# A change to a kernel

A Trainium2 kernel in raw Bass. Each change is traced through the code before it is run; then its result is given, and at the end why.

## The inputs

The reference program's inputs, by name, type and shape:

~~~text
x: float32 [4, 256, 256]
itok_BxS_13_99985: int32 [4, 256]
ctx_2048: float32 [4, 256, 256]
L0_ffn_gate_w: float32 [8, 256]
L0_ffn_w1: float32 [8, 176, 256]
L0_ffn_w2: float32 [8, 256, 176]
L0_ffn_w3: float32 [8, 176, 256]
L0_ffn_sw1: float32 [352, 256]
L0_ffn_sw2: float32 [256, 352]
L0_ffn_sw3: float32 [352, 256]
~~~

## The kernel

This version passes the check below.

~~~python
from contextlib import ExitStack
import concourse.bass as bass
from concourse import mybir
P = 128
T, D = 1024, 256
KD = D // P
HALVES = 2
TH = T // HALVES
TT = TH // P
EA = 4
FA = 256
IDS_PER_EXPERT = 12500 // EA
EB, IB = 8, 176
SHARED = 2 * IB
SHARED_TILES = -(-SHARED // P)
ROUTED_TILES = EB * IB // P
TILES_B = SHARED_TILES + ROUTED_TILES
WCOLS = 2 * KD * P + D
EPS = 1e-5
E_FLOAT = 2.718281828459045
TILES_A = EA * FA // P
STEPS_A = HALVES * TILES_A
STEPS_B = HALVES * TILES_B
STEPS = STEPS_A + STEPS_B
LAG_A = 2
RAW = 4
TOP = 2
AT_LN1_STATS, AT_LN1_NORM, AT_LN1_TURN = 0, 2, 4
AT_LN2A_STATS, AT_LN2A_NORM, AT_LN2A_TURN, AT_GATE_A, AT_ROUTE_A = 9, 10, 12, 13, 14
B0 = STEPS_A
AT_DENSE_A = B0 + 1
AT_LN2B_STATS, AT_LN2B_NORM, AT_LN2B_TURN, AT_GATE_B, AT_ROUTE_B = B0 + 1, B0 + 2, B0 + 5, B0 + 7, B0 + 8
AT_DENSE_B = B0 + 11
AT_OUT_A = B0 + TILES_B + 1
F32 = mybir.dt.float32
F32R = mybir.dt.float32r
I32 = mybir.dt.int32
U32 = mybir.dt.uint32
ALU = mybir.AluOpType
ACT = mybir.ActivationFunctionType
AX_X = mybir.AxisListType.X
def build(nc, x, tok, ctx_t, gate_t, w_b, consts, sel, out):
    x_tiles = x.rearrange("(t p) d -> p t d", p=P)
    out_tiles = out.rearrange("(t p) d -> p t d", p=P)
    with ExitStack() as ctx:
        def sb(name, shape, dt=F32):
            return ctx.enter_context(nc.sbuf_tensor(name, shape, dt))
        def bank(name):
            return ctx.enter_context(nc.psum_tensor(name, [P, 512], F32))
        def sem(name):
            return ctx.enter_context(nc.semaphore(name))
        xt = sb("xt", [P, HALVES * TT, D])
        ids = sb("ids", [P, T])
        cst = sb("cst", [P, P + TT * EB])
        ident = cst[:, 0:P]
        iota = cst[:, P:P + TT * EB].rearrange("p (t e) -> p t e", t=TT)
        sel_r = sb("sel_r", [P, ROUTED_TILES * P], F32R)
        c_raw = sb("c_raw", [P, EA, KD * D])
        c_hi = sb("c_hi", [P, EA, KD * D], F32R)
        c_lo = sb("c_lo", [P, EA, KD * D], F32R)
        w_raw = sb("w_raw", [P, RAW, WCOLS])
        w_hi = sb("w_hi", [P, TILES_B, WCOLS], F32R)
        w_lo = sb("w_lo", [P, TILES_B, WCOLS], F32R)
        sel_raw = w_raw[:, 0:2, :].rearrange("p a n -> p (a n)")[:, 0:ROUTED_TILES * P]
        g_raw = sb("g_raw", [P, KD, EB])
        g_hl = sb("g_hl", [P, KD, 2 * EB], F32R)
        stat = sb("stat", [P, TT, 6])
        mv = sb("mv", [P, TT, 2])
        var_eps = sb("var_eps", [P, TT])
        rstd = sb("rstd", [P, TT])
        power = sb("power", [P, TT])
        base_e = sb("base_e", [P, TT, EB])
        hn = sb("hn", [P, TT, D])
        ht_hi = [sb(f"ht_hi{s}", [P, KD, T], F32R) for s in range(2)]
        ht_lo = [sb(f"ht_lo{s}", [P, KD, T], F32R) for s in range(2)]
        tm = sb("tm", [P, 2, TH])
        sg = sb("sg", [P, 2, TH])
        hb = sb("hb", [P, 2, TH])
        ids_raw = hb[:, :, :].rearrange("p a n -> p (a n)").bitcast(I32)
        h_hi = [sb(f"h_hi{s}", [P, TH], F32R) for s in range(3)]
        h_lo = [sb(f"h_lo{s}", [P, TH], F32R) for s in range(3)]
        logit = sb("logit", [P, TT, EB])
        lmax = sb("lmax", [P, TT])
        lsub = sb("lsub", [P, TT, EB])
        lexp = sb("lexp", [P, TT, EB])
        lsum = sb("lsum", [P, TT])
        lrec = sb("lrec", [P, TT])
        score = sb("score", [P, TT, EB])
        top_w = sb("top_w", [P, TT, 8])
        top_i = sb("top_i", [P, TT, 8], U32)
        top_if = sb("top_if", [P, TT, TOP])
        hit = sb("hit", [P, TOP, TT, EB])
        part = sb("part", [P, TOP, TT, EB])
        dense = sb("dense", [P, TT, EB])
        dense_hl = sb("dense_hl", [P, TT, P])
        dense_r = sb("dense_r", [P, TT, EB], F32R)
        dense_t = [sb(f"dense_t{h}", [P, TH], F32R) for h in range(HALVES)]
        work = [bank(f"work{b}") for b in range(4)]
        acc = [bank(f"acc{b}") for b in range(4)]
        x_in = [sem(f"x_in{h}") for h in range(HALVES)]
        ids_in, cst_in, sel_in, g_in = sem("ids_in"), sem("cst_in"), sem("sel_in"), sem("g_in")
        c_in = [sem(f"c_in{e}") for e in range(EA)]
        w_in = [sem(f"w_in{s}") for s in range(RAW)]
        out_done = sem("out_done")
        fills = sem("fills")
        resid = sem("resid")
        stats, moments, vars_ready = sem("stats"), sem("moments"), sem("vars_ready")
        rstds, normed = sem("rstds"), sem("normed")
        turned = sem("turned")
        ht_his, ht_los = sem("ht_his"), sem("ht_los")
        ids_step, ids_ready = sem("ids_step"), sem("ids_ready")
        c_his, c_los, w_his, w_los = sem("c_his"), sem("c_los"), sem("w_his"), sem("w_los")
        sel_ready, g_his, g_los = sem("sel_ready"), sem("g_his"), sem("g_los")
        up_a = sem("up_a")
        up_b = sem("up_b")
        spread = sem("spread")
        masked = sem("masked")
        weighted = sem("weighted")
        silus, hiddens = sem("silus"), sem("hiddens")
        hid_his, hid_los = sem("hid_his"), sem("hid_los")
        downs = sem("downs")
        gated = sem("gated")
        route = sem("route")
        shifted, exps = sem("shifted"), sem("exps")
        dense_ready, dense_turned, dense_copied = sem("dense_ready"), sem("dense_turned"), sem("dense_copied")
        summed = sem("summed")
        block = ctx.enter_context(nc.Block())
        def half_a(n):
            return n // TILES_A
        def half_b(n):
            return (n - B0) // TILES_B
        def tile_b(n):
            return (n - B0) % TILES_B
        def routed(n):
            return n >= B0 and tile_b(n) >= SHARED_TILES
        def routed_before(n):
            return sum(routed(m) for m in range(B0, n))
        def f32(ap):
            return ap.bitcast(F32)
        @block.sync
        def _(sp):
            sp.dma_start(xt[:, 0:TT, :], x_tiles[:, 0:TT, :]).then_inc(x_in[0], 16)
            sp.dma_start(c_raw[:, 0, :], ctx_t[0]).then_inc(c_in[0], 16)
            sp.dma_start(xt[:, TT:2 * TT, :], x_tiles[:, TT:2 * TT, :]).then_inc(x_in[1], 16)
            for e in range(1, EA):
                sp.dma_start(c_raw[:, e, :], ctx_t[e]).then_inc(c_in[e], 16)
            sp.dma_start(sel_raw, sel).then_inc(sel_in, 16)
            for g in range(TILES_B):
                if g == 0:
                    sp.wait_ge(sel_ready, 1)
                if g >= RAW:
                    sp.wait_ge(w_los, g - RAW + 1)
                sp.dma_start(w_raw[:, g % RAW, :], w_b[g]).then_inc(w_in[g % RAW], 16)
            for h in range(HALVES):
                for b in range(2):
                    sp.wait_ge(summed, 2 * h + b + 1)
                    sp.dma_start(out_tiles[:, TT * h + 2 * b:TT * h + 2 * b + 2, :],
                                 xt[:, TT * h + 2 * b:TT * h + 2 * b + 2, :]).then_inc(out_done, 16)
            sp.wait_ge(out_done, 16 * 2 * HALVES)
        @block.gpsimd
        def _(pool):
            pool.memset(power[:, :], -0.5).then_inc(fills, 1)
            pool.memset(base_e[:, :, :], E_FLOAT).then_inc(fills, 1)
            pool.memset(dense_hl[:, :, :], 0.0).then_inc(fills, 1)
            pool.wait_ge(fills, 3)
            def rsqrt(n):
                pool.wait_ge(vars_ready, n + 1)
                if n >= 1:
                    pool.wait_ge(normed, TT * n)
                pool.tensor_tensor(rstd[:, :], var_eps[:, :], power[:, :], ALU.pow).then_inc(rstds, 1)
            def exponent(h):
                pool.wait_ge(shifted, h + 1)
                pool.tensor_tensor(lexp[:, :, :], base_e[:, :, :], lsub[:, :, :], ALU.pow).then_inc(exps, 1)
            rsqrt(0)
            for e in range(EA):
                pool.wait_ge(c_his, e + 1)
                pool.tensor_tensor(c_lo[:, e, :], c_raw[:, e, :], f32(c_hi[:, e, :]),
                                   ALU.subtract).then_inc(c_los, 1)
            rsqrt(1)
            for g in range(TILES_B):
                pool.wait_ge(w_his, g + 1)
                pool.tensor_tensor(w_lo[:, g, :], w_raw[:, g % RAW, :], f32(w_hi[:, g, :]),
                                   ALU.subtract).then_inc(w_los, 1)
                if g == AT_LN2A_STATS - 1:
                    rsqrt(2)
            exponent(0)
            rsqrt(3)
            exponent(1)
        @block.scalar
        def _(act):
            act.dma_start(cst[:, :], consts).then_inc(cst_in, 16)
            act.dma_start(ids_raw, tok.partition_broadcast(P)).then_inc(ids_in, 16)
            act.dma_start(g_raw[:, :, :], gate_t).then_inc(g_in, 16)
            nc.scalar.preload_act_table(ACT.Silu)
            def ctx_hi(e):
                act.wait_ge(c_in[e], 16)
                act.activation(c_hi[:, e, :], c_raw[:, e, :], ACT.Copy).then_inc(c_his, 1)
            def turn_hi(n, k, src):
                s, h = n // 2, n % 2
                act.wait_ge(turned, KD * n + k + 1)
                act.activation(ht_hi[s][:, k, TH * h:TH * h + TH], src[:, :], ACT.Copy).then_inc(ht_his, 1)
            def dense_copy(h):
                act.wait_ge(dense_turned, h + 1)
                act.activation(dense_t[h][:, :], work[3][:, :], ACT.Copy).then_inc(dense_copied, 1)
            ctx_hi(0)
            for k in range(KD):
                turn_hi(0, k, work[2 + k])
            for e in range(1, EA):
                ctx_hi(e)
            act.wait_ge(sel_in, 16)
            act.activation(sel_r[:, :], sel_raw, ACT.Copy).then_inc(sel_ready, 1)
            for n in range(STEPS):
                if n < B0:
                    act.wait_ge(masked, n + 1)
                    src = tm[:, n % 2, :]
                else:
                    act.wait_ge(up_a, n + 1)
                    src = work[0][:, :]
                if n >= 2:
                    act.wait_ge(hiddens, n - 1)
                act.activation(sg[:, n % 2, :], src, ACT.Silu).then_inc(silus, 1)
                act.wait_ge(hiddens, n + 1)
                if n >= 3:
                    act.wait_ge(downs, n - 2)
                act.activation(h_hi[n % 3][:, :], hb[:, n % 2, :], ACT.Copy).then_inc(hid_his, 1)
                if 1 <= n <= TILES_B:
                    g = n - 1
                    act.wait_ge(w_in[g % RAW], 16 * (g // RAW + 1))
                    act.activation(w_hi[:, g, :], w_raw[:, g % RAW, :], ACT.Copy).then_inc(w_his, 1)
                if n == AT_LN1_TURN:
                    for k in range(KD):
                        turn_hi(1, k, work[2 + k])
                if n == AT_LN2A_TURN:
                    for k in range(KD):
                        turn_hi(2, k, work[2 + k])
                for k in range(KD):
                    if n == AT_LN2B_TURN + k:
                        turn_hi(3, k, work[3])
                if n == AT_DENSE_A:
                    dense_copy(0)
                if n == AT_DENSE_B:
                    dense_copy(1)
        @block.vector
        def _(dve):
            def norm_stats(n):
                h = n % 2
                if n < 2:
                    dve.wait_ge(x_in[h], 16)
                else:
                    dve.wait_ge(downs, TILES_A * (h + 1))
                    for b in range(2):
                        rows = xt[:, TT * h + 2 * b:TT * h + 2 * b + 2, :].rearrange("p t d -> p (t d)")
                        dve.tensor_tensor(rows, acc[2 * h + b][:, :], rows, ALU.add).then_inc(resid, 1)
                    dve.wait_ge(resid, 2 * (h + 1))
                for t in range(TT):
                    dve.bn_stats(stat[:, t, :], xt[:, TT * h + t, :]).then_inc(stats, 1)
                for t in range(TT):
                    dve.wait_ge(stats, TT * n + t + 1)
                    dve.bn_aggr(mv[:, t, :], stat[:, t, :]).then_inc(moments, 1)
                dve.wait_ge(moments, TT * (n + 1))
                dve.tensor_scalar(var_eps[:, :], mv[:, :, 1], EPS, None, ALU.add).then_inc(vars_ready, 1)
            def norm_apply(n):
                h = n % 2
                dve.wait_ge(rstds, n + 1)
                if n >= 1:
                    dve.wait_ge(turned, KD * n)
                for t in range(TT):
                    dve.tensor_scalar(hn[:, t, :], xt[:, TT * h + t, :], mv[:, t, 0:1], rstd[:, t:t + 1],
                                      ALU.subtract, ALU.mult).then_inc(normed, 1)
            def turn_lo(n, k, src):
                s, h = n // 2, n % 2
                dve.wait_ge(ht_his, KD * n + k + 1)
                dve.tensor_tensor(ht_lo[s][:, k, TH * h:TH * h + TH], src[:, :],
                                  f32(ht_hi[s][:, k, TH * h:TH * h + TH]), ALU.subtract).then_inc(ht_los, 1)
            def expert_ids(h):
                cols = slice(TH * h, TH * h + TH)
                if h == 0:
                    dve.wait_ge(ids_in, 16)
                dve.tensor_scalar(ids[:, cols], ids_raw[:, cols], float(IDS_PER_EXPERT), None,
                                  ALU.is_ge).then_inc(ids_step, 1)
                for e in range(2, EA):
                    dve.wait_ge(ids_step, (EA - 1) * h + e - 1)
                    dve.scalar_tensor_tensor(out=ids[:, cols], in0=ids_raw[:, cols],
                                             scalar=float(e * IDS_PER_EXPERT), in1=ids[:, cols],
                                             op0=ALU.is_ge, op1=ALU.add).then_inc(ids_step, 1)
            LINKS = 15
            def link(h, i, ins):
                ins.then_inc(route, 1)
                dve.wait_ge(route, LINKS * h + i + 1)
            def bc(ap):
                return ap.unsqueeze(2).broadcast_to([P, TT, EB])
            def route_logits(h):
                dve.wait_ge(gated, h + 1)
                if h >= 1:
                    dve.wait_ge(exps, h)
                link(h, 0, dve.tensor_reduce(
                    logit[:, :, :], work[3][:, 0:TT * 2 * EB].rearrange("p (t s e) -> p t e s", t=TT, s=2),
                    AX_X, ALU.add))
                link(h, 1, dve.tensor_reduce(lmax[:, :], logit[:, :, :], AX_X, ALU.max))
                dve.tensor_tensor(lsub[:, :, :], logit[:, :, :], bc(lmax[:, :]),
                                  ALU.subtract).then_inc(shifted, 1)
            def route_weights(h):
                dve.wait_ge(exps, h + 1)
                link(h, 2, dve.tensor_reduce(lsum[:, :], lexp[:, :, :], AX_X, ALU.add))
                link(h, 3, dve.reciprocal(lrec[:, :], lsum[:, :]))
                link(h, 4, dve.tensor_tensor(score[:, :, :], lexp[:, :, :], bc(lrec[:, :]), ALU.mult))
                for t in range(TT):
                    ins = dve.max(top_w[:, t, :], score[:, t, :])
                link(h, 5, ins)
                for t in range(TT):
                    ins = dve.max_index(top_i[:, t, :], top_w[:, t, :], score[:, t, :])
                link(h, 6, ins)
                link(h, 7, dve.tensor_copy(top_if[:, :, :], top_i[:, :, 0:TOP]))
                for r in range(TOP):
                    ins = dve.tensor_tensor(hit[:, r, :, :], iota, bc(top_if[:, :, r]), ALU.is_equal)
                link(h, 8, ins)
                for r in range(TOP):
                    ins = dve.tensor_tensor(part[:, r, :, :], hit[:, r, :, :], bc(top_w[:, :, r]), ALU.mult)
                link(h, 9, ins)
                link(h, 10, dve.tensor_tensor(dense[:, :, :], part[:, 0, :, :], part[:, 1, :, :], ALU.add))
                link(h, 11, dve.tensor_copy(dense_r[:, :, :], dense[:, :, :]))
                if h == 0:
                    dve.wait_ge(fills, 3)
                else:
                    dve.wait_ge(dense_turned, h)
                dve.tensor_copy(dense_hl[:, :, 0:EB], f32(dense_r[:, :, :])).then_inc(dense_ready, 1)
                dve.tensor_tensor(dense_hl[:, :, EB:2 * EB], dense[:, :, :], f32(dense_r[:, :, :]),
                                  ALU.subtract).then_inc(dense_ready, 1)
                dve.wait_ge(dense_ready, 2 * (h + 1))
                dve.sem_inc(route, LINKS - 12)
            def hidden_lo(n):
                dve.wait_ge(hid_his, n + 1)
                if n >= 3:
                    dve.wait_ge(downs, n - 2)
                dve.tensor_tensor(h_lo[n % 3][:, :], hb[:, n % 2, :], f32(h_hi[n % 3][:, :]),
                                  ALU.subtract).then_inc(hid_los, 1)
            def output(h):
                dve.wait_ge(downs, B0 + TILES_B * (h + 1))
                for b in range(2):
                    rows = xt[:, TT * h + 2 * b:TT * h + 2 * b + 2, :].rearrange("p t d -> p (t d)")
                    dve.tensor_tensor(rows, acc[2 * h + b][:, :], rows, ALU.add).then_inc(summed, 1)
            norm_stats(0)
            expert_ids(0)
            norm_apply(0)
            for k in range(KD):
                turn_lo(0, k, work[2 + k])
            for n in range(STEPS):
                h_in = hb[:, n % 2, :]
                if n < B0:
                    h, e = half_a(n), n % TILES_A // (FA // P)
                    dve.wait_ge(up_a, n + 1)
                    if n == 0:
                        dve.wait_ge(ids_step, EA - 1)
                    if n == 1:
                        dve.wait_ge(ids_step, 2 * (EA - 1))
                    if n >= 2:
                        dve.wait_ge(silus, n - 1)
                        dve.wait_ge(hiddens, n - 1)
                    dve.scalar_tensor_tensor(out=tm[:, n % 2, :], in0=ids[:, TH * h:TH * h + TH],
                                             scalar=float(e), in1=work[n % 2][:, :], op0=ALU.is_equal,
                                             op1=ALU.mult).then_inc(masked, 1)
                    if n >= 1:
                        hidden_lo(n - 1)
                    dve.wait_ge(silus, n + 1)
                    if n >= 2:
                        dve.wait_ge(hid_los, n - 1)
                    dve.tensor_tensor(h_in, sg[:, n % 2, :], tm[:, n % 2, :], ALU.mult).then_inc(hiddens, 1)
                else:
                    hidden_lo(n - 1)
                    gate = sg[:, n % 2, :]
                    dve.wait_ge(silus, n + 1)
                    if routed(n):
                        dve.wait_ge(spread, routed_before(n) + 1)
                        dve.tensor_tensor(tm[:, n % 2, :], work[2][:, :], gate, ALU.mult).then_inc(weighted, 1)
                        dve.wait_ge(weighted, routed_before(n) + 1)
                        gate = tm[:, n % 2, :]
                    dve.wait_ge(up_b, n - B0 + 1)
                    dve.wait_ge(hid_los, n - 1)
                    dve.tensor_tensor(h_in, work[1][:, :], gate, ALU.mult).then_inc(hiddens, 1)
                if n == AT_LN1_STATS:
                    norm_stats(1)
                    expert_ids(1)
                if n == AT_LN1_NORM:
                    norm_apply(1)
                    dve.wait_ge(g_in, 16)
                    dve.tensor_copy(g_hl[:, :, 0:EB], g_raw[:, :, :]).then_inc(g_his, 1)
                    dve.wait_ge(g_his, 1)
                    dve.tensor_tensor(g_hl[:, :, EB:2 * EB], g_raw[:, :, :], f32(g_hl[:, :, 0:EB]),
                                      ALU.subtract).then_inc(g_los, 1)
                if n == AT_LN1_TURN:
                    for k in range(KD):
                        turn_lo(1, k, work[2 + k])
                if n == AT_LN2A_STATS:
                    norm_stats(2)
                if n == AT_LN2A_NORM:
                    norm_apply(2)
                if n == AT_LN2A_TURN:
                    for k in range(KD):
                        turn_lo(2, k, work[2 + k])
                if n == AT_GATE_A:
                    dve.wait_ge(cst_in, 16)
                    route_logits(0)
                if n == AT_ROUTE_A:
                    route_weights(0)
                if n == AT_LN2B_STATS:
                    norm_stats(3)
                if n == AT_LN2B_NORM:
                    norm_apply(3)
                for k in range(KD):
                    if n == AT_LN2B_TURN + k:
                        turn_lo(3, k, work[3])
                if n == AT_GATE_B:
                    route_logits(1)
                if n == AT_ROUTE_B:
                    route_weights(1)
                if n == AT_OUT_A:
                    output(0)
            hidden_lo(STEPS - 1)
            output(1)
        @block.tensor
        def _(pe):
            def turn(n, k, dst):
                pe.wait_ge(normed, TT * (n + 1))
                if n >= 1:
                    pe.wait_ge(ht_los, KD * n - KD + k + 1)
                for t in range(TT):
                    mm = pe.transpose(dst[:, P * t:P * t + P], hn[:, t, P * k:P * k + P], ident)
                mm.then_inc(turned, 1)
            def up_passes(dst, hi, lo, s, h):
                cols = slice(TH * h, TH * h + TH)
                for k in range(KD):
                    for w, v in ((hi, ht_hi[s]), (hi, ht_lo[s]), (lo, ht_hi[s])):
                        mm = pe.matmul(dst[:, :], w(k), v[:, k, cols], start=(k == 0 and w is hi and v is ht_hi[s]),
                                       stop=(k == KD - 1 and w is lo))
                return mm
            def up(n):
                if n < B0:
                    h, e, f = half_a(n), n % TILES_A // (FA // P), n % (FA // P)
                    pe.wait_ge(c_los, e + 1)
                    pe.wait_ge(ht_los, KD * (h + 1))
                    if n >= 2:
                        pe.wait_ge(masked, n - 1)
                    up_passes(work[n % 2], lambda k: c_hi[:, e, D * k + P * f:D * k + P * f + P],
                              lambda k: c_lo[:, e, D * k + P * f:D * k + P * f + P], 0, h).then_inc(up_a, 1)
                    return
                h, g = half_b(n), tile_b(n)
                if routed(n):
                    r = routed_before(n)
                    if r == 0:
                        pe.wait_ge(sel_ready, 1)
                    pe.wait_ge(dense_copied, h + 1)
                    if r >= 1:
                        pe.wait_ge(weighted, r)
                    j = g - SHARED_TILES
                    pe.matmul(work[2][:, :], sel_r[:, P * j:P * j + P], dense_t[h][:, :],
                              start=True, stop=True).then_inc(spread, 1)
                pe.wait_ge(w_los, g + 1)
                pe.wait_ge(ht_los, KD * (2 + h + 1))
                if n == B0:
                    pe.wait_ge(masked, STEPS_A)
                else:
                    pe.wait_ge(silus, n)
                up_passes(work[0], lambda k: w_hi[:, g, P * k:P * k + P],
                          lambda k: w_lo[:, g, P * k:P * k + P], 1, h).then_inc(up_a, 1)
                if n > B0:
                    pe.wait_ge(hiddens, n)
                up_passes(work[1], lambda k: w_hi[:, g, P * (KD + k):P * (KD + k) + P],
                          lambda k: w_lo[:, g, P * (KD + k):P * (KD + k) + P], 1, h).then_inc(up_b, 1)
            def down(n):
                if n < B0:
                    h, first, last = half_a(n), n % TILES_A == 0, n % TILES_A == TILES_A - 1
                    e, f = n % TILES_A // (FA // P), n % (FA // P)
                    hi, lo = c_hi[:, e, D * f:D * f + D], c_lo[:, e, D * f:D * f + D]
                else:
                    h, g = half_b(n), tile_b(n)
                    first, last = g == 0, g == TILES_B - 1
                    hi, lo = w_hi[:, g, WCOLS - D:WCOLS], w_lo[:, g, WCOLS - D:WCOLS]
                    if first:
                        pe.wait_ge(resid, 2 * (h + 1))
                pe.wait_ge(hid_los, n + 1)
                for t in range(TT):
                    rows, cols = slice(P * t, P * t + P), slice(D * (t % 2), D * (t % 2) + D)
                    for i, (v, w) in enumerate(((h_hi, hi), (h_hi, lo), (h_lo, hi))):
                        mm = pe.matmul(acc[2 * h + t // 2][:, cols], v[n % 3][:, rows], w,
                                       start=(first and i == 0 and t % 2 == 0), stop=(last and i == 2),
                                       skip_group_check=True)
                mm.then_inc(downs, 1)
            def gate(h):
                pe.wait_ge(g_los, 1)
                pe.wait_ge(ht_los, KD * (2 + h + 1))
                for t in range(TT):
                    rows = slice(TH * h + P * t, TH * h + P * t + P)
                    for k in range(KD):
                        for v in (ht_hi[1], ht_lo[1]):
                            mm = pe.matmul(work[3][:, 2 * EB * t:2 * EB * t + 2 * EB], v[:, k, rows], g_hl[:, k, :],
                                           start=(k == 0 and v is ht_hi[1]), stop=(k == KD - 1 and v is ht_lo[1]))
                mm.then_inc(gated, 1)
            def dense_turn(h):
                pe.wait_ge(dense_ready, 2 * (h + 1))
                for t in range(TT):
                    mm = pe.transpose(work[3][:, P * t:P * t + P], dense_hl[:, t, :], ident)
                mm.then_inc(dense_turned, 1)
            pe.wait_ge(cst_in, 16)
            for k in range(KD):
                turn(0, k, work[2 + k])
            for n in range(STEPS):
                up(n)
                if n == AT_LN1_TURN:
                    for k in range(KD):
                        turn(1, k, work[2 + k])
                if n == AT_LN2A_TURN:
                    for k in range(KD):
                        turn(2, k, work[2 + k])
                if n == AT_GATE_A:
                    gate(0)
                if n == AT_DENSE_A:
                    dense_turn(0)
                for k in range(KD):
                    if n == AT_LN2B_TURN + k:
                        if k == 0:
                            pe.wait_ge(dense_copied, 1)
                        else:
                            pe.wait_ge(ht_los, KD * 3 + k)
                        turn(3, k, work[3])
                if n == AT_GATE_B:
                    gate(1)
                if n == AT_DENSE_B:
                    dense_turn(1)
                if n < B0:
                    if n >= LAG_A:
                        down(n - LAG_A)
                else:
                    if n == B0:
                        down(n - LAG_A)
                    down(n - 1)
            down(STEPS - 1)
def kernel(**inputs):
    import numpy as np
    import concourse.bacc as bacc
    from concourse.bass_utils import run_bass_kernel_spmd as run
    x = np.asarray(inputs["x"])
    tok = np.ascontiguousarray(np.asarray(inputs["itok_BxS_13_99985"]).reshape(T))
    c = np.asarray(inputs["ctx_2048"])
    ctx_t = np.ascontiguousarray(c.transpose(0, 2, 1).reshape(EA, KD, P, D).transpose(0, 2, 1, 3).reshape(EA, P, KD * D))
    def hidden_rows(shared, experts):
        s = np.zeros((SHARED_TILES * P, D), shared.dtype)
        s[:SHARED] = shared
        return np.concatenate([s, experts.reshape(EB * IB, D)]).reshape(TILES_B, P, D)
    def width_major(rows):
        return rows.transpose(0, 2, 1).reshape(TILES_B, KD, P, P).transpose(0, 2, 1, 3).reshape(TILES_B, P, KD * P)
    a = {k: np.asarray(inputs["L0_ffn_" + k]) for k in ("gate_w", "w1", "w2", "w3", "sw1", "sw2", "sw3")}
    w_b = np.ascontiguousarray(np.concatenate([
        width_major(hidden_rows(a["sw1"], a["w1"])), width_major(hidden_rows(a["sw3"], a["w3"])),
        hidden_rows(a["sw2"].T, a["w2"].transpose(0, 2, 1))], axis=2))
    gate_t = np.ascontiguousarray(a["gate_w"].T.reshape(KD, P, EB).transpose(1, 0, 2))
    consts = np.concatenate([np.eye(P, dtype=np.float32),
                             np.tile(np.arange(EB, dtype=np.float32), (P, TT))], axis=1)
    owner = np.arange(EB * IB) // IB
    sel = np.zeros((P, EB * IB), np.float32)
    sel[:2 * EB] = np.tile(owner == np.arange(EB)[:, None], (2, 1))
    nc = bacc.Bacc("TRN2", target_bir_lowering=False, num_devices=1)
    arrays, args = {}, []
    for name, v in (("x", np.ascontiguousarray(x.reshape(T, D))), ("tok", tok), ("ctx_t", ctx_t),
                    ("gate_t", gate_t), ("w_b", w_b), ("consts", consts), ("sel", sel)):
        arrays[name] = v
        args.append(nc.dram_tensor(name, v.shape, mybir.dt.from_np(v.dtype), kind="ExternalInput").ap())
    args.append(nc.dram_tensor("out", (T, D), F32, kind="ExternalOutput").ap())
    build(nc, *args)
    r = run(nc, [arrays], core_ids=[0])
    return r.results[0]["out"].reshape(x.shape)
~~~

## The check

Each version is built for the chip and then run in the instruction-level simulator with its race detector on. The run must end, and the outputs must be finite and agree with the reference within bounds. A version can fail by a data race, a semaphore race, a deadlock, NaN or inf, wrong values, a read of memory that it has not written, or a refusal by the build. The simulator fills memory that was never written with NaN and refuses most reads of bytes that still belong to an earlier tile.

## Change 1, to the kernel above

~~~diff
--- before.py
+++ after.py
@@ -25,13 +25,14 @@
 LAG_A = 2
 RAW = 4
 TOP = 2
-AT_LN1_STATS, AT_LN1_NORM, AT_LN1_TURN = 0, 2, 4
-AT_LN2A_STATS, AT_LN2A_NORM, AT_LN2A_TURN, AT_GATE_A, AT_ROUTE_A = 9, 10, 12, 13, 14
 B0 = STEPS_A
-AT_DENSE_A = B0 + 1
-AT_LN2B_STATS, AT_LN2B_NORM, AT_LN2B_TURN, AT_GATE_B, AT_ROUTE_B = B0 + 1, B0 + 2, B0 + 5, B0 + 7, B0 + 8
-AT_DENSE_B = B0 + 11
-AT_OUT_A = B0 + TILES_B + 1
+LN1B = dict(stats=0, apply=3, turn=5, copy=6)
+LN2A = dict(stats=9, apply=11, turn=12, copy=13)
+LN2B = dict(stats=B0 + 2, apply=B0 + 4, turn=B0 + 6, copy=B0 + 6)
+ROUTE = [dict(gate=14, logits=14, weights=B0, turn=B0 + 1),
+         dict(gate=B0 + 8, logits=B0 + 9, weights=B0 + 11, turn=B0 + 12)]
+OUT_A = B0 + TILES_B + 1
+W_LO_IN_A = 8
 F32 = mybir.dt.float32
 F32R = mybir.dt.float32r
 I32 = mybir.dt.int32
@@ -97,7 +98,7 @@
         dense_t = [sb(f"dense_t{h}", [P, TH], F32R) for h in range(HALVES)]
         work = [bank(f"work{b}") for b in range(4)]
         acc = [bank(f"acc{b}") for b in range(4)]
-        x_in = [sem(f"x_in{h}") for h in range(HALVES)]
+        x_in = [sem(f"x_in{i}") for i in range(2 * HALVES)]
         ids_in, cst_in, sel_in, g_in = sem("ids_in"), sem("cst_in"), sem("sel_in"), sem("g_in")
         c_in = [sem(f"c_in{e}") for e in range(EA)]
         w_in = [sem(f"w_in{s}") for s in range(RAW)]
@@ -123,7 +124,8 @@
         route = sem("route")
         shifted, exps = sem("shifted"), sem("exps")
         dense_ready, dense_turned, dense_copied = sem("dense_ready"), sem("dense_turned"), sem("dense_copied")
-        summed = sem("summed")
+        first_pairs = sem("first_pairs")
+        results = sem("results")
         block = ctx.enter_context(nc.Block())
         def half_a(n):
             return n // TILES_A
@@ -139,9 +141,11 @@
             return ap.bitcast(F32)
         @block.sync
         def _(sp):
-            sp.dma_start(xt[:, 0:TT, :], x_tiles[:, 0:TT, :]).then_inc(x_in[0], 16)
+            for i in range(2):
+                sp.dma_start(xt[:, 2 * i:2 * i + 2, :], x_tiles[:, 2 * i:2 * i + 2, :]).then_inc(x_in[i], 16)
             sp.dma_start(c_raw[:, 0, :], ctx_t[0]).then_inc(c_in[0], 16)
-            sp.dma_start(xt[:, TT:2 * TT, :], x_tiles[:, TT:2 * TT, :]).then_inc(x_in[1], 16)
+            for i in range(2, 4):
+                sp.dma_start(xt[:, 2 * i:2 * i + 2, :], x_tiles[:, 2 * i:2 * i + 2, :]).then_inc(x_in[i], 16)
             for e in range(1, EA):
                 sp.dma_start(c_raw[:, e, :], ctx_t[e]).then_inc(c_in[e], 16)
             sp.dma_start(sel_raw, sel).then_inc(sel_in, 16)
@@ -153,7 +157,7 @@
                 sp.dma_start(w_raw[:, g % RAW, :], w_b[g]).then_inc(w_in[g % RAW], 16)
             for h in range(HALVES):
                 for b in range(2):
-                    sp.wait_ge(summed, 2 * h + b + 1)
+                    sp.wait_ge(results, 2 * h + b + 1)
                     sp.dma_start(out_tiles[:, TT * h + 2 * b:TT * h + 2 * b + 2, :],
                                  xt[:, TT * h + 2 * b:TT * h + 2 * b + 2, :]).then_inc(out_done, 16)
             sp.wait_ge(out_done, 16 * 2 * HALVES)
@@ -171,25 +175,40 @@
             def exponent(h):
                 pool.wait_ge(shifted, h + 1)
                 pool.tensor_tensor(lexp[:, :, :], base_e[:, :, :], lsub[:, :, :], ALU.pow).then_inc(exps, 1)
+            def weights_lo(g):
+                pool.wait_ge(w_his, g + 1)
+                pool.tensor_tensor(w_lo[:, g, :], w_raw[:, g % RAW, :], f32(w_hi[:, g, :]),
+                                   ALU.subtract).then_inc(w_los, 1)
             rsqrt(0)
             for e in range(EA):
                 pool.wait_ge(c_his, e + 1)
                 pool.tensor_tensor(c_lo[:, e, :], c_raw[:, e, :], f32(c_hi[:, e, :]),
                                    ALU.subtract).then_inc(c_los, 1)
-            rsqrt(1)
-            for g in range(TILES_B):
-                pool.wait_ge(w_his, g + 1)
-                pool.tensor_tensor(w_lo[:, g, :], w_raw[:, g % RAW, :], f32(w_hi[:, g, :]),
-                                   ALU.subtract).then_inc(w_los, 1)
-                if g == AT_LN2A_STATS - 1:
+            for n in range(STEPS_A):
+                pool.wait_ge(hid_his, n + 1)
+                if n >= 3:
+                    pool.wait_ge(downs, n - 2)
+                pool.tensor_tensor(h_lo[n % 3][:, :], hb[:, n % 2, :], f32(h_hi[n % 3][:, :]),
+                                   ALU.subtract).then_inc(hid_los, 1)
+                if n == LN1B["stats"] + 1:
+                    rsqrt(1)
+                if n == LN2A["stats"] + 1:
                     rsqrt(2)
-            exponent(0)
+                if n % 2 == 1 and n // 2 < W_LO_IN_A:
+                    weights_lo(n // 2)
+                if n == ROUTE[0]["logits"]:
+                    exponent(0)
+            rest = list(range(W_LO_IN_A, TILES_B))
+            weights_lo(rest[0])
+            weights_lo(rest[1])
             rsqrt(3)
+            for g in rest[2:]:
+                weights_lo(g)
             exponent(1)
         @block.scalar
         def _(act):
+            act.dma_start(ids_raw, tok.partition_broadcast(P)).then_inc(ids_in, 16)
             act.dma_start(cst[:, :], consts).then_inc(cst_in, 16)
-            act.dma_start(ids_raw, tok.partition_broadcast(P)).then_inc(ids_in, 16)
             act.dma_start(g_raw[:, :, :], gate_t).then_inc(g_in, 16)
             nc.scalar.preload_act_table(ACT.Silu)
             def ctx_hi(e):
@@ -202,6 +221,7 @@
             def dense_copy(h):
                 act.wait_ge(dense_turned, h + 1)
                 act.activation(dense_t[h][:, :], work[3][:, :], ACT.Copy).then_inc(dense_copied, 1)
+            split_at = [2 * g for g in range(W_LO_IN_A)] + [B0 + g for g in range(TILES_B - W_LO_IN_A)]
             ctx_hi(0)
             for k in range(KD):
                 turn_hi(0, k, work[2 + k])
@@ -223,48 +243,47 @@
                 if n >= 3:
                     act.wait_ge(downs, n - 2)
                 act.activation(h_hi[n % 3][:, :], hb[:, n % 2, :], ACT.Copy).then_inc(hid_his, 1)
-                if 1 <= n <= TILES_B:
-                    g = n - 1
+                if n in split_at:
+                    g = split_at.index(n)
                     act.wait_ge(w_in[g % RAW], 16 * (g // RAW + 1))
                     act.activation(w_hi[:, g, :], w_raw[:, g % RAW, :], ACT.Copy).then_inc(w_his, 1)
-                if n == AT_LN1_TURN:
+                if n == LN1B["copy"]:
                     for k in range(KD):
                         turn_hi(1, k, work[2 + k])
-                if n == AT_LN2A_TURN:
+                if n == LN2A["copy"]:
                     for k in range(KD):
                         turn_hi(2, k, work[2 + k])
                 for k in range(KD):
-                    if n == AT_LN2B_TURN + k:
+                    if n == LN2B["copy"] + k:
                         turn_hi(3, k, work[3])
-                if n == AT_DENSE_A:
-                    dense_copy(0)
-                if n == AT_DENSE_B:
-                    dense_copy(1)
+                for h in range(HALVES):
+                    if n == ROUTE[h]["turn"]:
+                        dense_copy(h)
         @block.vector
         def _(dve):
-            def norm_stats(n):
+            def norm_stats(n, b):
                 h = n % 2
                 if n < 2:
-                    dve.wait_ge(x_in[h], 16)
+                    dve.wait_ge(x_in[2 * h + b], 16)
                 else:
                     dve.wait_ge(downs, TILES_A * (h + 1))
-                    for b in range(2):
-                        rows = xt[:, TT * h + 2 * b:TT * h + 2 * b + 2, :].rearrange("p t d -> p (t d)")
-                        dve.tensor_tensor(rows, acc[2 * h + b][:, :], rows, ALU.add).then_inc(resid, 1)
-                    dve.wait_ge(resid, 2 * (h + 1))
-                for t in range(TT):
+                    rows = xt[:, TT * h + 2 * b:TT * h + 2 * b + 2, :].rearrange("p t d -> p (t d)")
+                    dve.tensor_tensor(rows, acc[2 * h + b][:, :], rows, ALU.add).then_inc(resid, 1)
+                    dve.wait_ge(resid, 2 * h + b + 1)
+                for t in range(2 * b, 2 * b + 2):
                     dve.bn_stats(stat[:, t, :], xt[:, TT * h + t, :]).then_inc(stats, 1)
-                for t in range(TT):
+                for t in range(2 * b, 2 * b + 2):
                     dve.wait_ge(stats, TT * n + t + 1)
                     dve.bn_aggr(mv[:, t, :], stat[:, t, :]).then_inc(moments, 1)
-                dve.wait_ge(moments, TT * (n + 1))
-                dve.tensor_scalar(var_eps[:, :], mv[:, :, 1], EPS, None, ALU.add).then_inc(vars_ready, 1)
-            def norm_apply(n):
+                if b == 1:
+                    dve.wait_ge(moments, TT * (n + 1))
+                    dve.tensor_scalar(var_eps[:, :], mv[:, :, 1], EPS, None, ALU.add).then_inc(vars_ready, 1)
+            def norm_apply(n, b):
                 h = n % 2
                 dve.wait_ge(rstds, n + 1)
                 if n >= 1:
                     dve.wait_ge(turned, KD * n)
-                for t in range(TT):
+                for t in range(2 * b, 2 * b + 2):
                     dve.tensor_scalar(hn[:, t, :], xt[:, TT * h + t, :], mv[:, t, 0:1], rstd[:, t:t + 1],
                                       ALU.subtract, ALU.mult).then_inc(normed, 1)
             def turn_lo(n, k, src):
@@ -334,14 +353,46 @@
                     dve.wait_ge(downs, n - 2)
                 dve.tensor_tensor(h_lo[n % 3][:, :], hb[:, n % 2, :], f32(h_hi[n % 3][:, :]),
                                   ALU.subtract).then_inc(hid_los, 1)
-            def output(h):
-                dve.wait_ge(downs, B0 + TILES_B * (h + 1))
+            def output(h, b):
+                if b == 0:
+                    dve.wait_ge(first_pairs, h + 1)
+                else:
+                    dve.wait_ge(downs, B0 + TILES_B * (h + 1))
+                rows = xt[:, TT * h + 2 * b:TT * h + 2 * b + 2, :].rearrange("p t d -> p (t d)")
+                dve.tensor_tensor(rows, acc[2 * h + b][:, :], rows, ALU.add).then_inc(results, 1)
+            def between(n):
+                for m, at in ((1, LN1B), (2, LN2A), (3, LN2B)):
+                    for b in range(2):
+                        if n == at["stats"] + b:
+                            norm_stats(m, b)
+                        if n == at["apply"] + b - (m == 2):
+                            norm_apply(m, b)
+                    for k in range(KD):
+                        if m < 3 and n == at["copy"]:
+                            turn_lo(m, k, work[2 + k])
+                        if m == 3 and n == at["copy"] + k:
+                            turn_lo(m, k, work[3])
+                if n == 2:
+                    dve.wait_ge(g_in, 16)
+                    dve.tensor_copy(g_hl[:, :, 0:EB], g_raw[:, :, :]).then_inc(g_his, 1)
+                    dve.wait_ge(g_his, 1)
+                    dve.tensor_tensor(g_hl[:, :, EB:2 * EB], g_raw[:, :, :], f32(g_hl[:, :, 0:EB]),
+                                      ALU.subtract).then_inc(g_los, 1)
+                for h in range(HALVES):
+                    if n == ROUTE[h]["logits"]:
+                        dve.wait_ge(cst_in, 16)
+                        route_logits(h)
+                    if n == ROUTE[h]["weights"]:
+                        route_weights(h)
                 for b in range(2):
-                    rows = xt[:, TT * h + 2 * b:TT * h + 2 * b + 2, :].rearrange("p t d -> p (t d)")
-                    dve.tensor_tensor(rows, acc[2 * h + b][:, :], rows, ALU.add).then_inc(summed, 1)
-            norm_stats(0)
+                    if n == OUT_A + b:
+                        output(0, b)
+            for b in range(2):
+                norm_stats(0, b)
             expert_ids(0)
-            norm_apply(0)
+            for b in range(2):
+                norm_apply(0, b)
+            expert_ids(1)
             for k in range(KD):
                 turn_lo(0, k, work[2 + k])
             for n in range(STEPS):
@@ -350,8 +401,6 @@
                     h, e = half_a(n), n % TILES_A // (FA // P)
                     dve.wait_ge(up_a, n + 1)
                     if n == 0:
-                        dve.wait_ge(ids_step, EA - 1)
-                    if n == 1:
                         dve.wait_ge(ids_step, 2 * (EA - 1))
                     if n >= 2:
                         dve.wait_ge(silus, n - 1)
@@ -359,14 +408,14 @@
                     dve.scalar_tensor_tensor(out=tm[:, n % 2, :], in0=ids[:, TH * h:TH * h + TH],
                                              scalar=float(e), in1=work[n % 2][:, :], op0=ALU.is_equal,
                                              op1=ALU.mult).then_inc(masked, 1)
-                    if n >= 1:
-                        hidden_lo(n - 1)
+                    between(n)
                     dve.wait_ge(silus, n + 1)
                     if n >= 2:
                         dve.wait_ge(hid_los, n - 1)
                     dve.tensor_tensor(h_in, sg[:, n % 2, :], tm[:, n % 2, :], ALU.mult).then_inc(hiddens, 1)
                 else:
-                    hidden_lo(n - 1)
+                    if n > B0:
+                        hidden_lo(n - 1)
                     gate = sg[:, n % 2, :]
                     dve.wait_ge(silus, n + 1)
                     if routed(n):
@@ -377,46 +426,10 @@
                     dve.wait_ge(up_b, n - B0 + 1)
                     dve.wait_ge(hid_los, n - 1)
                     dve.tensor_tensor(h_in, work[1][:, :], gate, ALU.mult).then_inc(hiddens, 1)
-                if n == AT_LN1_STATS:
-                    norm_stats(1)
-                    expert_ids(1)
-                if n == AT_LN1_NORM:
-                    norm_apply(1)
-                    dve.wait_ge(g_in, 16)
-                    dve.tensor_copy(g_hl[:, :, 0:EB], g_raw[:, :, :]).then_inc(g_his, 1)
-                    dve.wait_ge(g_his, 1)
-                    dve.tensor_tensor(g_hl[:, :, EB:2 * EB], g_raw[:, :, :], f32(g_hl[:, :, 0:EB]),
-                                      ALU.subtract).then_inc(g_los, 1)
-                if n == AT_LN1_TURN:
-                    for k in range(KD):
-                        turn_lo(1, k, work[2 + k])
-                if n == AT_LN2A_STATS:
-                    norm_stats(2)
-                if n == AT_LN2A_NORM:
-                    norm_apply(2)
-                if n == AT_LN2A_TURN:
-                    for k in range(KD):
-                        turn_lo(2, k, work[2 + k])
-                if n == AT_GATE_A:
-                    dve.wait_ge(cst_in, 16)
-                    route_logits(0)
-                if n == AT_ROUTE_A:
-                    route_weights(0)
-                if n == AT_LN2B_STATS:
-                    norm_stats(3)
-                if n == AT_LN2B_NORM:
-                    norm_apply(3)
-                for k in range(KD):
-                    if n == AT_LN2B_TURN + k:
-                        turn_lo(3, k, work[3])
-                if n == AT_GATE_B:
-                    route_logits(1)
-                if n == AT_ROUTE_B:
-                    route_weights(1)
-                if n == AT_OUT_A:
-                    output(0)
+                    between(n)
             hidden_lo(STEPS - 1)
-            output(1)
+            for b in range(2):
+                output(1, b)
         @block.tensor
         def _(pe):
             def turn(n, k, dst):
@@ -484,6 +497,8 @@
                         mm = pe.matmul(acc[2 * h + t // 2][:, cols], v[n % 3][:, rows], w,
                                        start=(first and i == 0 and t % 2 == 0), stop=(last and i == 2),
                                        skip_group_check=True)
+                    if n >= B0 and last and t == 1:
+                        mm.then_inc(first_pairs, 1)
                 mm.then_inc(downs, 1)
             def gate(h):
                 pe.wait_ge(g_los, 1)
@@ -505,34 +520,29 @@
                 turn(0, k, work[2 + k])
             for n in range(STEPS):
                 up(n)
-                if n == AT_LN1_TURN:
-                    for k in range(KD):
-                        turn(1, k, work[2 + k])
-                if n == AT_LN2A_TURN:
-                    for k in range(KD):
-                        turn(2, k, work[2 + k])
-                if n == AT_GATE_A:
-                    gate(0)
-                if n == AT_DENSE_A:
-                    dense_turn(0)
+                if n < B0:
+                    if n >= LAG_A:
+                        down(n - LAG_A)
+                else:
+                    if n == B0:
+                        down(n - LAG_A)
+                    down(n - 1)
+                for m, at in ((1, LN1B), (2, LN2A)):
+                    if n == at["turn"]:
+                        for k in range(KD):
+                            turn(m, k, work[2 + k])
                 for k in range(KD):
-                    if n == AT_LN2B_TURN + k:
+                    if n == LN2B["turn"] + k:
                         if k == 0:
                             pe.wait_ge(dense_copied, 1)
                         else:
                             pe.wait_ge(ht_los, KD * 3 + k)
                         turn(3, k, work[3])
-                if n == AT_GATE_B:
-                    gate(1)
-                if n == AT_DENSE_B:
-                    dense_turn(1)
-                if n < B0:
-                    if n >= LAG_A:
-                        down(n - LAG_A)
-                else:
-                    if n == B0:
-                        down(n - LAG_A)
-                    down(n - 1)
+                for h in range(HALVES):
+                    if n == ROUTE[h]["gate"]:
+                        gate(h)
+                    if n == ROUTE[h]["turn"]:
+                        dense_turn(h)
             down(STEPS - 1)
 def kernel(**inputs):
     import numpy as np
~~~

### Trace

**Step 1. Diff inventory.**
- Constants: the `AT_*` names become the `LN1B`, `LN2A`, `LN2B` and `ROUTE` tables, plus `OUT_A` and `W_LO_IN_A = 8`. LN1 turn is at 5 and copy at 6; LN2A turn is at 12 and copy at 13.
- Semaphores: `x_in` grows to four, `summed` becomes `results`, and `first_pairs` is new.
- SP: `xt` is loaded in pairs of row tiles, and the output waits on `results`.
- Pool: it now makes `h_lo` for phase A, increments `hid_los`, and interleaves `rsqrt`, `weights_lo` and `exponent`.
- ACT: the DMA order changes (`ids_raw` first), `w_hi` follows `split_at`, and turn copies move to `copy`.
- DVE: `norm_stats`, `norm_apply` and `output` are split by `b`; `between(n)` is new; `expert_ids(1)` moves ahead of the loop; phase A loses `hidden_lo`.
- PE: `down` moves ahead of the turns, `first_pairs` gets an increment, and gate and dense turns move.

**Step 2. Sizes.** TILES_A = 8, so B0 = 16. SHARED_TILES = 3 and ROUTED_TILES = 11, so TILES_B = 14 and STEPS = 44. No SBUF tensor or PSUM bank is added. Three extra semaphores in all keep the count below the 256 on the core, of which some are reserved.

**Step 3. Input loads.** Does `norm_stats(0, b)` read only landed rows? It waits `x_in[2*h + b] >= 16`: indices 0 and 1 for n=0, then 2 and 3 for n=1. Each semaphore has one DMA covering row tiles 2i and 2i+1, and `t` runs over `2*b, 2*b+1`. These agree.

**Step 4. `ids_raw` aliases `hb`.** Can a hidden write overwrite token ids still being read? `expert_ids(1)` is now issued before step 0. The wait `ids_step >= 2*(EA-1) = 6` at n=0 precedes the first write of `hb[:, 0, :]`. Each half contributes 3 increments, giving 6. The first `hb` write is ordered behind all id reads.

**Step 5. Pool `h_lo`, first trips.**
- n=0: Pool waits `hid_his >= 1`, which ACT gives after reading `hb[0]` and writing `h_hi[0]`. It then writes `h_lo[0]`; `hid_los` = 1.
- n=2: DVE waits `hid_los >= 1` before rewriting `hb[0]`, so Pool's read is finished. ACT's earlier read is implied by the same chain.
- n=3: Pool waits `downs >= 1` before rewriting `h_lo[0]`, and ACT does likewise for `h_hi[0]`. `down(0)` itself waited `hid_los >= 1`, so Pool's read of `h_hi[0]` is also over.

Operands are SBUF only, so the Trainium skill's PSUM rule for GpSimd ("PSUM — Partial Sum Buffer") is respected.

**Step 6. Weight split.** `split_at` = 0,2,...,14 and then 16..21, which is 14 entries. ACT n=0 waits `w_in[0] >= 16`; SP issues that load after `sel_ready`, which ACT gives before its loop. Pool does `weights_lo(0)` at n=1. Slot reuse for g=4 waits `w_los >= 1`, available after Pool n=1, while ACT needs g=4 only at n=8. No cycle here.

**Step 7. LN1 up to the transpose.** `between(0)` runs `norm_stats(1,0)`. `between(1)` runs `norm_stats(1,1)`, bringing `vars_ready` to 2. Pool runs `rsqrt(1)` after its n=1 `h_lo`, which needs `hid_his >= 2`, hence `hiddens >= 2`; DVE supplies that at the end of step 1 with no dependence on `rstds`. `between(3)` and `between(4)` run `norm_apply(1,0)` and `(1,1)`, waiting `rstds >= 2`; `normed` reaches 8. The `turned >= 2` wait protects `hn`. PE at n=5 waits `normed >= 8` and `ht_los >= k+1`, both reachable, so `turned` reaches 4. Steps 0 to 5 run through.

**Step 8. Step 6 on DVE.** Is the turn copy available when `turn_lo` wants it? The phase A code is now:
- `...op1=ALU.mult).then_inc(masked, 1)`
- `between(n)`
- `dve.wait_ge(silus, n + 1)`
- `...ALU.mult).then_inc(hiddens, 1)`

At n=6, `at["copy"]` of LN1B equals 6, so `between(6)` calls `turn_lo(1, 0, work[2])`. Its wait is `dve.wait_ge(ht_his, KD * n + k + 1)` with n=1, k=0, that is `ht_his >= 3`. At this point only `turn_hi(0, 0)` and `turn_hi(0, 1)` have run, so `ht_his` = 2. DVE has incremented `hiddens` for steps 0..5 only, so `hiddens` = 6.

**Step 9. Step 6 on ACT.** ACT executes, in order: wait `masked >= 7` (met), wait `hiddens >= 5` (met), Silu, then `act.wait_ge(hiddens, n + 1)`, that is `hiddens >= 7`. Only after that wait come the `h_hi` copy, the `n in split_at` block, and `if n == LN1B["copy"]:` with `turn_hi(1, k, ...)`. No other place increments `ht_his`. ACT needs `hiddens` = 7; the seventh increment sits behind `between(6)` on DVE; `between(6)` needs `ht_his` = 3; and that increment sits behind ACT's wait. Both are in-order streams, so the cycle is closed on every schedule.

**Step 10. Could another engine break it?** `hiddens` is incremented only by DVE and `ht_his` only by ACT. Pool stops at n=6 on `hid_his >= 7`. PE can finish `up(7)`, whose `masked >= 6` is met, and `down(5)`, then stops in `up(8)` at `masked >= 7` or soon after. Nothing supplies the missing counts. In the former layout `turn_lo` followed the `hiddens` increment of the same step; moving `between` ahead removed that slack. Step 13 has the same shape for `turn_lo(2, ...)`.

**Step 11. Remaining places.** The phase B branch calls `between(n)` after the `hiddens` increment, so `turn_lo(3, k)` at 22 and 23 has no such cycle. `first_pairs` is incremented once per half, on the t=1 matmul, and `downs` on t=3; `output(h, 0)` waits h+1. `rest` starts at g=8, matching ACT's step 16. None of these is reached.

**Step 12. Weighing.** No unordered access was found in steps 0 to 5. The cycle between DVE in `between(6)` and ACT at `hiddens >= 7` does not depend on timing. The forecast is a deadlock in step 6 of phase A.

Verdict before the run: it deadlocks (chance of passing: 2 in 100).

### Result

The version deadlocked.

~~~text
DeadlockException: Deadlock detected!
simulate(): machine quiescent with 7 timeline(s) still parked — deadlock:
  Core 0: ACT waits for DVE, DVE waits for ACT.
  Core 0: ACT is stuck at I-258 (EventSemaphore, just before kernel.py:245): hiddens (Sem142) is 6 and must be >= 7. DVE I-634 (TensorTensor, kernel.py:415) would add 1, but comes 3 instructions after I-629, where DVE is stuck; 37 more instructions would add to it.
  Core 0: DVE is stuck at I-629 (TensorTensor, kernel.py:292): ht_his (Sem125) is 2 and must be >= 3. ACT I-263 (Activation, kernel.py:220) would add 1, but comes 3 instructions after I-258, where ACT is stuck; 5 more instructions would add to it.
  Core 0: PL is stuck at I-136 (EventSemaphore, just before kernel.py:191): hid_his (Sem143) is 6 and must be >= 7. ACT I-259 (Activation, kernel.py:245) would add 1, but comes 1 instruction after I-258, where ACT is stuck; 37 more instructions would add to it.
  Core 0: SP is stuck at I-73 (DMACopy, kernel.py:157): w_los (Sem132) is 3 and must be >= 4. PL I-142 (TensorTensor, kernel.py:180) would add 1, but comes 4 instructions after I-136, where PL is stuck; 10 more instructions would add to it.
  Core 0: PE is stuck at I-1290 (EventSemaphore, just before kernel.py:446): ht_los (Sem126) is 2 and must be >= 4. DVE I-629 (TensorTensor, kernel.py:292) would add 1, but DVE is stuck at it; 5 more instructions would add to it.
~~~

## Trying a fix

Steps 8 to 10 found it: ACT's `hiddens` 6, needs 7, and DVE's `ht_his` 2, needs 3, form the cycle. `turn_lo` moves one step later. Likewise `norm_apply(2, 0)` precedes `norm_stats(2, 1)`, and DVE can add to `hid_los` before Pool's sixteenth increment.

~~~diff
--- before.py
+++ after.py
@@ -366,8 +366,8 @@
                         if n == at["stats"] + b:
                             norm_stats(m, b)
-                        if n == at["apply"] + b - (m == 2):
+                        if n == at["apply"] + b:
                             norm_apply(m, b)
                     for k in range(KD):
-                        if m < 3 and n == at["copy"]:
+                        if m < 3 and n == at["copy"] + 1:
                             turn_lo(m, k, work[2 + k])
                         if m == 3 and n == at["copy"] + k:
@@ -425,5 +425,5 @@
                         gate = tm[:, n % 2, :]
                     dve.wait_ge(up_b, n - B0 + 1)
-                    dve.wait_ge(hid_los, n - 1)
+                    dve.wait_ge(hid_los, n)
                     dve.tensor_tensor(h_in, work[1][:, :], gate, ALU.mult).then_inc(hiddens, 1)
                     between(n)
~~~

`turn_lo` at steps 7 and 14 needs only ACT's previous step, before `up(8)` and `gate(0)` need it. `norm_apply(2, b)` at 11 and 12 follows `rsqrt(2)` and still feeds the turn at 12. Waiting for `hid_los` 16 at B0 orders Pool before DVE's seventeenth increment, and Pool can reach it. The remaining risk is an unseen race in phase B, whose steps never ran; it looks small. Chance of passing: 85 in 100.

The patched version passed the check.

The pass confirms the three changed lines together: the run ends with no race reported and outputs within bounds. No run tested any of the three lines alone, and the patched version was not run on a chip. The patch cures the fault. It gives up one step of lead for `turn_lo` and for `norm_apply(2, b)`. Only at B0 does the `hid_los` line order the handover; in each later step it also waits for the `hidden_lo(n - 1)` just issued, where n - 1 was enough for the reuse of `hb`. Another place to mend is ACT, with its `turn_hi` loops ahead of `act.wait_ge(hiddens, n + 1)`.

## Why change 1 failed

The deciding rule comes from the code: when each of two in-order streams waits for an increment that stands behind the other's wait, no schedule frees them. Before the change, `turn_lo` came after that step's `hiddens` increment, which protected these lines.

Two more rules bear on the lines mended beside it. A stream that waits for another engine's result must first issue what that engine needs from it for the result: `rsqrt(2)` needs the increment of `vars_ready` that `norm_stats(2, 1)` makes. And where two engines increment one semaphore, an increment that a wait does not count, but that could otherwise stand in for one it counts, must be ordered after that wait or after the increments it counts. Before the change, DVE alone incremented `hid_los`.

A chip would hang too, since no engine could supply either count (not run).

The trace in hindsight. Steps 8 and 9 decided it, and the message confirms their counts.

Step 10 is false where it says "then stops in `up(8)` at `masked >= 7`". DVE had already given `masked` = 7. PE stops at `ht_los` >= KD·(1+1) = 4 with the count at 2.

The trace missed two later faults, neither reached by the first run. At n=10, `at["apply"] + b - (m == 2)` calls `norm_apply(2, 0)` before `norm_stats(2, 1)`, so it waits `rstds` >= 3 with `vars_ready` still 2: a certain second deadlock. Step 5 checks the Pool's early trips but not the handover at B0. There `down(15)` waits `hid_los` >= 16, which 15 Pool increments plus the one from DVE's `hidden_lo(16)` can meet: a semaphore race. The cycle at n=13, which step 10 named, is gone from the patched version, where `turn_lo(2, k)` runs at n=14.

To carry over. When work moves ahead of an engine's increment within a loop step, check that every count it waits for is produced by the partner engine before that partner waits for the same increment. Continue through the later trips, since a first deadlock can hide another.
